# A change to a kernel

A Trainium2 kernel in raw Bass. Each change is traced through the code before it is run; then its result is given, and at the end why.

## The inputs

From the reference program:

~~~python
kernel_name = 'mk_prb_d1_jaxref_r8_e23d6b'
~~~

The reference program's inputs, by name, type and shape:

~~~text
L0_attn_x: float32 [16, 256, 128]
L0_attn_w_q: float32 [128, 128]
L0_attn_s_q: float32 []
L0_attn_b_q: float32 [128]
L0_attn_w_k: float32 [128, 128]
L0_attn_s_k: float32 []
L0_attn_b_k: float32 [128]
L0_attn_w_v: float32 [128, 128]
L0_attn_s_v: float32 []
L0_attn_b_v: float32 [128]
L0_attn_w_o: float32 [128, 128]
L0_attn_s_o: float32 []
L0_attn_b_o: float32 [128]
L0_ffn_k0: bool [256, 512]
L0_ffn_k1: bool [512, 512]
L0_ffn_k2: bool [512, 128]
L0_ffn_s0: float32 []
L0_ffn_s1: float32 []
L0_ffn_s2: float32 []
~~~

## The kernel

This version passes the check below. Parts that the changes do not touch are left out, as marked.

~~~python
import itertools
from contextlib import ExitStack
import concourse.bass as bass
from concourse import mybir
BATCH, SEQ, HID = 16, 256, 128
HEADS, DH = 16, 8
HALF = HEADS // 2
PAIRS = HEADS // 2
FEAT = 512
P = 128
TT = SEQ // P
FB = FEAT // P
QPARTS, KPARTS = 3, 2
ROWS = DH * QPARTS * KPARTS
MROWS = ROWS + QPARTS
TILE = P // 2
COLS = HALF * SEQ
HROWS = QPARTS * HALF
GROUP = 4
GROUPS = HEADS // GROUP
VC = 32
TURN = 32
EPS = 1e-5
EXP_SCALE = float(DH) ** -0.5
X_UP = 2.0 ** 12
W0_DOWN = 2.0 ** -4
W1_DOWN = 2.0 ** -9
XN_MOST = 11.32
K_UP = 2.0 ** 14
FFN_SCALE = 2.0 * 2.0 * 2.0 / (X_UP * W0_DOWN * W1_DOWN)
EXP_LAG = 8
PE_AT = {"maxT0": 5, "maxT1": 9, "o": 22, "q": -10, "l2": -1, "k": -9, "l1_3": -3, "l1_0": -7, "l0a": -10,
         "ctx1": 16, "ctx2": 16, "ctx0": 12, "v": 1, "l1_1": -5, "l1_2": -6, "xT": -13, "l0b": -9}
ACT_AT = {"q_mid": -7, "q": -10, "max0": 5, "v": 1, "ffn": -1, "r1a": -5, "max1": 8, "xT": -13, "r0b": -9,
          "r1b": -3, "r0a": -10, "k": -9}
DVE_AT = {"r0a": -9, "meanvar": -20, "r1b": -2, "r1a": -4, "stats": -22, "turned1": 17, "turned2": 17, "r0b": -8,
          "outs": 22, "back": 20, "rden": 19, "turned0": 13}
POOL_AT = {"q_lo": -6, "k_lo": -8, "split0": 4, "split1": 7, "q_rest": -7, "xT_lo": -11, "norm": -18,
           "xres": -12, "ctxn": 19, "y": 3}
SP_AT = {"rows": -3, "max0": 7, "k_store": -5, "q_store": -4, "x": -24, "out": 24, "max1": 11}
FFN_WORK = ("l0a", "l0b", "l1_0", "l1_1", "l1_2", "l1_3", "l2", "r0a", "r0b", "r1a", "r1b", "ffn", "y")
FFN_LATER = {0: -7, 1: -1, BATCH - 2: 8, BATCH - 1: 8}
INPUT_WORK = ("norm", "xT", "xT_lo")
INPUT_LATER = {1: -22}
LAST_LATER = {"ctx0": 1, "ctx2": 4, "v": 2, "maxT1": -1, "l1_1": -1, "l1_2": 4, "l1_3": 2, "r1b": 2, "l2": 4, "ffn": 4}
LAST_WORK = ("ctx2", "turned2")
FIRST_SLOT = -40
END_SLOT = BATCH * PAIRS + 30
L1_BLOCKS = ("l1_0", "l1_1", "l1_2", "l1_3")
BANK = {"l0a": 0, "l1_0": 0, "maxT0": 0, "maxT1": 1, "xT": 1, "o": 1, "l0b": 1, "v": 1, "k": 2, "l1_2": 2,
        "l2": 3, "q": 3, "ctx0": 3, "ctx1": 3, "ctx2": 2}
def slot_of(table, work, b):
    later = FFN_LATER if work in FFN_WORK else INPUT_LATER if work in INPUT_WORK else {}
    last = LAST_LATER.get(work, 0) if b == BATCH - 1 else 0
    return PAIRS * b + table[work] + later.get(b, 0) + last
def stands(work, b):
    return b == BATCH - 1 or work not in LAST_WORK
def due(table, s):
    return [(work, b) for work in table for b in range(BATCH) if stands(work, b) and slot_of(table, work, b) == s]
def pair_in(s):
    return [divmod(s, PAIRS)] if 0 <= s < PAIRS * BATCH else []
def at_least(eng, sem, v):
    if v > 0:
        eng.wait_ge(sem, v)
def build(nc, x, w4, bqkv, bo, sc7, k0, k1, k2, out):
    f32, bf16, f16, u8 = mybir.dt.float32, mybir.dt.bfloat16, mybir.dt.float16, mybir.dt.uint8
    ALU, ACT, AX = mybir.AluOpType, mybir.ActivationFunctionType, mybir.AxisListType
    q_scratch = nc.dram_tensor("q_scratch", (2, QPARTS, 2 * DH, HALF, SEQ), bf16, kind="Internal").ap()
    k_scratch = nc.dram_tensor("k_scratch", (2, KPARTS, 2 * DH, HALF, SEQ), f16, kind="Internal").ap()
    with ExitStack() as ctx:
        def sb(name, shape, dt):
            return ctx.enter_context(nc.sbuf_tensor(name, shape, dt))
        def sem(name):
            return ctx.enter_context(nc.semaphore(name))
        w_sb = sb("w_sb", [P, 4, HID], f32)
        bqkv_sb = sb("bqkv_sb", [P, 3], f32)
        bo_sb = sb("bo_sb", [P, HID], f32)
# ... lines 78 to 80 left out
        k0_sb = sb("k0_sb", [P, 2, FEAT], u8)
        k1_sb = sb("k1_sb", [P, FB, FEAT], u8)
        k2_sb = sb("k2_sb", [P, FB, HID], u8)
        w0d = sb("w0d", [P, FEAT], f16)
        w0 = sb("w0", [P, FEAT], f16)
        w1 = sb("w1", [P, FB, FEAT], f16)
# ... lines 87 to 100 left out
        stats = sb("stats", [P, TT, 6], f32)
        meanvar = sb("meanvar", [P, TT, 2], f32)
# ... lines 103 to 108 left out
        xres = [sb(f"xres{n}", [P, TT, HID], f32) for n in range(3)]
        xT = [sb(f"xT{n}", [P, SEQ], f32) for n in range(2)]
        xT_hi = [sb(f"xT_hi{n}", [P, SEQ], f16) for n in range(3)]
        xT_lo = [sb(f"xT_lo{n}", [P, SEQ], f16) for n in range(3)]
# ... lines 113 to 123 left out
        r0_hi = sb("r0_hi", [P, FB, SEQ], f16)
        r0_lo = sb("r0_lo", [P, FB, SEQ], f16)
        r1_hi = sb("r1_hi", [P, FB, SEQ], f16)
        r1_lo = sb("r1_lo", [P, FB, SEQ], f16)
        ffn = [sb(f"ffn{n}", [P, TT, HID], f32) for n in range(2)]
# ... lines 129 to 133 left out
        ctxn = sb("ctxn", [P, SEQ // TURN, GROUPS, DH], f32)
        ctxT = sb("ctxT", [P, SEQ], f32)
        outs = [sb(f"outs{n}", [P, TT, HID], f32) for n in range(2)]
        max_pair = ctx.enter_context(nc.psum_tensor("max_pair", [P, 4 * SEQ], f32))
        exp_pair = ctx.enter_context(nc.psum_tensor("exp_pair", [P, 4 * SEQ], f32))
        work = [ctx.enter_context(nc.psum_tensor(f"work{n}", [P, 2 * SEQ], f32)) for n in range(4)]
        def max_banks(b, p):
            return exp_pair if b == 0 and p % 2 else max_pair
        def exp_banks(b, p):
            return max_pair if b == BATCH - 1 and p % 2 else exp_pair
        def psum(name):
            return work[BANK[name]]
        attn_weights_loaded = sem("attn_weights_loaded")
# ... lines 147 to 170 left out
        w0_ready = sem("w0_ready")
        w1_ready = sem("w1_ready")
# ... lines 173 to 181 left out
        xT_psum = sem("xT_psum")
        xT_copied = sem("xT_copied")
        xT_split = sem("xT_split")
        q_psum = sem("q_psum")
        k_psum = sem("k_psum")
        q_scaled = sem("q_scaled")
        k_scaled = sem("k_scaled")
# ... lines 189 to 192 left out
        q_mid_ready = sem("q_mid_ready")
        q_lo_ready = sem("q_lo_ready")
        max_psum = sem("max_psum")
        max_ready = sem("max_ready")
        max_split_step = sem("max_split_step")
        max_part_zeroed = sem("max_part_zeroed")
        max_parts_ready = sem("max_parts_ready")
        maxT_psum = sem("maxT_psum")
        max_rows_ready = sem("max_rows_ready")
        v_psum = sem("v_psum")
        v_ready = sem("v_ready")
        l0_psum = sem("l0_psum")
        r0_hi_ready = sem("r0_hi_ready")
        r0_ready = sem("r0_ready")
        l1_psum = sem("l1_psum")
        r1_hi_ready = sem("r1_hi_ready")
        r1_ready = sem("r1_ready")
        l2_psum = sem("l2_psum")
        ffn_ready = sem("ffn_ready")
        y_ready = sem("y_ready")
        exp_psum = sem("exp_psum")
        probs_ready = sem("probs_ready")
        ctx_psum = sem("ctx_psum")
        ctx_turned = sem("ctx_turned")
        rden_ready = sem("rden_ready")
        ctxn_ready = sem("ctxn_ready")
        ctxT_ready = sem("ctxT_ready")
        o_psum = sem("o_psum")
        out_ready = sem("out_ready")
        N_ATTN_DMAS = 3
        N_FFN_DMAS = 3
        LOADS = 16 * 2 * 2 * KPARTS
        MAX_LOADS = 16 * 2
        block = ctx.enter_context(nc.Block())
        def part_rows(par, part):
            first = par * TILE + part * DH * QPARTS
            return slice(first, first + DH * QPARTS)
        def store_q(eng, b):
            at_least(eng, rows_loaded[(b - 2) % 3], LOADS * ((b - 2) // 3 + 1) if b >= 2 else 0)
            eng.wait_ge(q_hi_ready, b + 1)
            eng.wait_ge(q_mid_ready, b + 1)
            eng.wait_ge(q_lo_ready, b + 1)
            eng.dma_start(q_scratch[b % 2].rearrange("r d e t -> (d e) r t"), q_part[:, :, :]
                          ).then_inc(q_stored[b % 2], 16)
        def store_k(eng, b):
            at_least(eng, rows_loaded[(b - 2) % 3], LOADS * ((b - 2) // 3 + 1) if b >= 2 else 0)
            eng.wait_ge(k_hi_ready, b + 1)
            eng.wait_ge(k_lo_ready, b + 1)
            eng.dma_start(k_scratch[b % 2].rearrange("r d e t -> (d e) r t"), k_part[:, :, :]
                          ).then_inc(k_stored[b % 2], 16)
        def load_k(eng, b):
            eng.wait_ge(k_stored[b % 2], 16 * (b // 2 + 1))
            at_least(eng, exp_psum, PAIRS * (b - 2))
            for par, part in itertools.product(range(2), range(KPARTS)):
                src = k_scratch[b % 2, part, par * DH:(par + 1) * DH].rearrange("d e t -> d (e t)")
                eng.dma_start(k_rows[b % 3][part_rows(par, part), :],
                              src.unsqueeze(1).to_broadcast([DH, QPARTS, COLS])).then_inc(rows_loaded[b % 3], 16)
        def load_q(eng, b):
            eng.wait_ge(q_stored[b % 2], 16 * (b // 2 + 1))
            at_least(eng, exp_psum, PAIRS * (b - 2))
            for par, part in itertools.product(range(2), range(KPARTS)):
                src = q_scratch[b % 2, :, par * DH:(par + 1) * DH].rearrange("r d e t -> d r (e t)")
                eng.dma_start(q_rows[b % 3][part_rows(par, part), :], src).then_inc(rows_loaded[b % 3], 16)
        @block.sync
        def _(sp):
            def load_x(b):
                at_least(sp, xn_ready, b - 1)
                at_least(sp, xres_ready, b - 1)
                sp.dma_start(xin[b % 2][:, :, :], x[b:b + 1, :, :].rearrange("a (t p) c -> p (a t) c", p=P)
                             ).then_inc(x_loaded[b % 2], 16)
            def store_max(b, half):
                sp.wait_ge(max_rows_ready, 2 * b + half + 1)
                for par in range(2):
                    sp.dma_start(q_rows[b % 3][par * TILE + ROWS:par * TILE + MROWS,
                                               half * COLS // 2:(half + 1) * COLS // 2],
                                 max_rows[half][par * HROWS:(par + 1) * HROWS, :]).then_inc(max_rows_loaded[half], 16)
            def store_out(b):
                sp.wait_ge(out_ready, b + 1)
                sp.dma_start(out[b:b + 1, :, :].rearrange("a (t p) c -> p (a t) c", p=P),
                             outs[b % 2][:, :, :]).then_inc(out_stored[b % 2], 16)
            def load_weights():
                u32 = mybir.dt.uint32
                for dst, src, loaded in (
                        (w_sb[:, :, :], w4, attn_weights_loaded),
                        (sc_sb[:, :], sc7.to_broadcast([P, 7]), attn_weights_loaded),
                        (bqkv_sb[:, :], bqkv, attn_weights_loaded),
                        (k0_sb[:, :, :].bitcast(u32), k0.rearrange("(a p) f -> p a f", p=P), ffn_weights_loaded),
                        (k1_sb[:, :, :].bitcast(u32), k1.rearrange("(a p) f -> p a f", p=P), ffn_weights_loaded),
                        (k2_sb[:, :, :].bitcast(u32), k2.rearrange("(a p) f -> p a f", p=P), ffn_weights_loaded),
                        (bo_sb[:, :], bo.to_broadcast([P, HID]), bo_loaded)):
                    sp.dma_start(dst, src).then_inc(loaded, 16)
            load_x(0)
            load_weights()
            load_x(1)
            store_k(sp, 0)
            store_q(sp, 0)
            load_q(sp, 0)
            sp.wait_ge(ones_ready, 3)
            for n in range(3):
                for par in range(2):
                    sp.dma_start(k_rows[n][par * TILE + ROWS:par * TILE + MROWS, :],
                                 ones[:, :].rearrange("r (x t) -> r x t", x=1).to_broadcast([QPARTS, HALF, SEQ])
                                 ).then_inc(ones_loaded, 16)
            for s in range(FIRST_SLOT, END_SLOT):
                for job, b in due(SP_AT, s):
                    if job == "max0":
                        store_max(b, 0)
                    elif job == "max1":
                        store_max(b, 1)
                    elif job == "q_store" and b > 0:
                        store_q(sp, b)
                    elif job == "k_store" and b > 0:
                        store_k(sp, b)
                    elif job == "rows" and b > 0:
                        load_k(sp, b)
                        load_q(sp, b)
                    elif job == "x" and b > 1:
                        load_x(b)
                    elif job == "out":
                        store_out(b)
            for n in range(2):
                sp.wait_ge(out_stored[n], 16 * BATCH // 2)
        def split_xT(engine, eng, b):
            eng.wait_ge(xT_copied, 2 * b + 2)
            at_least(eng, l0_psum, 2 * (b - 2))
            engine.tensor_tensor(xT_lo[b % 3][:, :], xT[b % 2][:, :], xT_hi[b % 3][:, :], ALU.subtract
                                 ).then_inc(xT_split, 1)
        def split_k(engine, eng, b):
            eng.wait_ge(k_hi_ready, b + 1)
            engine.tensor_tensor(k_part[:, 1, :], qk[:, 1, :], k_part[:, 0, :], ALU.subtract).then_inc(k_lo_ready, 1)
        def rest_q(engine, eng, b):
            eng.wait_ge(q_hi_ready, b + 1)
            engine.tensor_tensor(q_rest[:, :], qk[:, 0, :], q_part[:, 0, :], ALU.subtract).then_inc(q_rest_ready, 1)
        def split_q(engine, eng, b):
            eng.wait_ge(q_mid_ready, b + 1)
            engine.tensor_tensor(q_part[:, 2, :], q_rest[:, :], q_part[:, 1, :], ALU.subtract).then_inc(q_lo_ready, 1)
        def split_max(engine, eng, b, half):
# ... lines 330 to 335 left out
            if b == 0:
                eng.wait_ge(max_part_zeroed, 1)
            engine.tensor_copy(part[:, 0], full).then_inc(max_split_step, 1)
            eng.wait_ge(max_split_step, done + 1)
            engine.tensor_tensor(rest, full, part[:, 0], ALU.subtract).then_inc(max_split_step, 1)
            eng.wait_ge(max_split_step, done + 2)
            engine.tensor_copy(part[:, 1], rest).then_inc(max_split_step, 1)
            eng.wait_ge(max_split_step, done + 3)
            engine.tensor_tensor(part[:, 2], rest, part[:, 1], ALU.subtract).then_inc(max_parts_ready, 1)
        @block.gpsimd
        def _(pool):
# ... lines 347 to 354 left out
            def add_residual(b):
                pool.wait_ge(ffn_ready, b + 1)
                pool.wait_ge(xres_ready, b + 1)
                at_least(pool, out_ready, b - 2)
                nc.gpsimd.tensor_tensor(y[b % 3][:, :, :], ffn[b % 2][:, :, :], xres[b % 3][:, :, :], ALU.add
                                        ).then_inc(y_ready, 1)
            def add_bias(b):
                if b == 0:
                    pool.wait_ge(bo_all_ready, 1)
                pool.wait_ge(x_loaded[b % 2], 16 * (b // 2 + 1))
                at_least(pool, y_ready, b - 2)
                nc.gpsimd.tensor_tensor(xres[b % 3][:, :, :], xin[b % 2][:, :, :],
                                        bo_all[:, :, :].to_broadcast([P, TT, HID]), ALU.add).then_inc(xres_ready, 1)
# ... lines 368 to 430 left out
        def _(act):
# ... lines 432 to 439 left out
            def copy_maxima(b, half):
                act.wait_ge(maxT_psum, 2 * b + half + 1)
                at_least(act, max_rows_loaded[half], MAX_LOADS * b)
                src = psum(f"maxT{half}")[:, :].bitcast(bf16)
                nc.scalar.activation(max_rows[half][:, :], src[0:2 * HROWS, 0:P], ACT.Copy
                                     ).then_inc(max_rows_ready, 1)
            def copy_xT(b):
                act.wait_ge(xT_psum, b + 1)
                at_least(act, v_psum, b - 1)
                at_least(act, l0_psum, 2 * (b - 2))
                bank = psum("xT")[:, 0:SEQ]
                nc.scalar.activation(xT[b % 2][:, :], bank, ACT.Copy, scale=X_UP).then_inc(xT_copied, 1)
                nc.scalar.activation(xT_hi[b % 3][:, :], bank, ACT.Copy, scale=X_UP).then_inc(xT_copied, 1)
            def scale_q(b):
                act.wait_ge(q_psum, b + 1)
                at_least(act, q_rest_ready, b)
                nc.scalar.activation(qk[:, 0, :], psum("q")[:, 0:SEQ], ACT.Identity, scale=rows_scale[:, 0:1],
                                     bias=k_bias[:, 0:1]).then_inc(q_scaled, 1)
            def cut_q_hi(b):
                act.wait_ge(q_scaled, b + 1)
                at_least(act, q_stored[(b - 1) % 2], 16 * ((b - 1) // 2 + 1))
                nc.scalar.activation(q_part[:, 0, :], qk[:, 0, :], ACT.Copy).then_inc(q_hi_ready, 1)
            def cut_q_mid(b):
                act.wait_ge(q_rest_ready, b + 1)
                nc.scalar.activation(q_part[:, 1, :], q_rest[:, :], ACT.Copy).then_inc(q_mid_ready, 1)
            def scale_k(b):
                act.wait_ge(k_psum, b + 1)
                at_least(act, k_lo_ready, b)
                nc.scalar.activation(qk[:, 1, :], psum("k")[:, 0:SEQ], ACT.Identity, scale=rows_scale[:, 1:2],
                                     bias=k_bias[:, 1:2]).then_inc(k_scaled, 1)
            def cut_k_hi(b):
                act.wait_ge(k_scaled, b + 1)
                at_least(act, k_stored[(b - 1) % 2], 16 * ((b - 1) // 2 + 1))
                nc.scalar.activation(k_part[:, 0, :], qk[:, 1, :], ACT.Copy).then_inc(k_hi_ready, 1)
            def relu_hi(k, bank, dst, ready):
                nc.scalar.activation(dst[:, 2 * k:2 * k + 2, :].rearrange("p m t -> p (m t)"), bank[:, :],
                                     ACT.Relu).then_inc(ready, 1)
            def relu0(b, k):
                act.wait_ge(l0_psum, 2 * b + k + 1)
                at_least(act, l1_psum, 2 * b)
                relu_hi(k, psum(f"l0{'ab'[k]}"), r0_hi, r0_hi_ready)
            def relu1(b, k):
                act.wait_ge(l1_psum, 2 * b + k + 1)
                at_least(act, l2_psum, b)
                relu_hi(k, psum(f"l1_{2 * k}"), r1_hi, r1_hi_ready)
            def copy_v(b):
                act.wait_ge(v_psum, b + 1)
                at_least(act, ctx_psum, 2 * (b - 1))
                if b == 0:
                    act.wait_ge(v_ones_ready, 2)
                    act.wait_ge(sc_down_ready, 1)
                nc.scalar.activation(
                    v_ext[b % 2][:, :, :, 0:DH],
                    psum("v")[:, 0:TT * HID].rearrange("p (t h d) -> p t h d", t=TT, d=DH), ACT.Copy,
                    scale=sc_down[:, 2:3]).then_inc(v_ready, 1)
            def scale_ffn(b):
                if b == 0:
                    act.wait_ge(ffn_scale_ready, 1)
                act.wait_ge(l2_psum, b + 1)
                at_least(act, y_ready, b - 1)
                nc.scalar.activation(ffn[b % 2][:, :, :].rearrange("p t c -> p (t c)"), psum("l2")[:, 0:TT * HID],
                                     ACT.Copy, scale=ffn_scale[:, :]).then_inc(ffn_ready, 1)
            def second_layer_weights(half):
                blocks = slice(half * FB // 2, (half + 1) * FB // 2)
                act.wait_ge(setup_step, 3)
                act.wait_ge(ffn_weights_loaded, 16 * N_FFN_DMAS)
                nc.scalar.activation(w1[:, blocks, :], k1_sb[:, blocks, :], ACT.Identity, scale=sgn[:, 5:6],
                                     bias=sgn[:, 6:7]).then_inc(w1_ready, 1)
            act.wait_ge(half_ready, 2)
            nc.scalar.activation(table_load[:, :], eps[:, :], ACT.Exp)
            act.wait_ge(attn_weights_loaded, 16 * N_ATTN_DMAS)
            nc.scalar.activation(wk_abs[:, :], w_sb[:, 1, :], ACT.Abs).then_inc(wk_abs_ready, 1)
            act.wait_ge(ones_ready, 2)
            nc.scalar.activation(bv_cols[:, :], ones_sq[:, :], ACT.Copy, scale=bqkv_sb[:, 2:3]
# ... lines 514 to 554 left out
        def _(dve):
            def token_stats(b):
                dve.wait_ge(x_loaded[b % 2], 16 * (b // 2 + 1))
                at_least(dve, meanvar_ready, TT * b)
                for t in range(TT):
                    nc.vector.bn_stats(stats[:, t, :], xin[b % 2][:, t, :]).then_inc(ln_step, 1)
            def mean_and_variance(b):
                dve.wait_ge(ln_step, TT * (b + 1))
                at_least(dve, xn_ready, b)
                for t in range(TT):
                    nc.vector.bn_aggr(meanvar[:, t, :], stats[:, t, :]).then_inc(meanvar_ready, 1)
            def maxima(b, p):
                dve.wait_ge(max_psum, PAIRS * b + p + 1)
                if p % GROUP == 0:
                    at_least(dve, max_parts_ready, 2 * (b - 1) + p // GROUP + 1)
                nc.vector.tensor_reduce(out=neg_max[:, p // GROUP, :, p % GROUP, :],
                                        in_=max_banks(b, p)[:, :].rearrange("p (x q k) -> p x q k", x=2, q=TT),
                                        op=ALU.max, axis=AX.X, negate=True).then_inc(max_ready, 1)
            def turn_context(b, half):
                dve.wait_ge(ctx_psum, 2 * b + half + 1)
                at_least(dve, ctxn_ready, b)
                nc.vector.transpose(turned[:, 2 * half:2 * half + 2, :, :].rearrange("p g b c -> p (g b c)"),
                                    psum("ctx0")[:, :]).then_inc(ctx_turned, 1)
            def denominators(b):
                dve.wait_ge(ctx_turned, 2 * b + 2)
                at_least(dve, ctxn_ready, b)
                nc.vector.reciprocal(rden[:, :, :], turned[:, :, :, DH]).then_inc(rden_ready, 1)
            def turn_last_group(g):
                dve.wait_ge(ctx_psum, 2 * BATCH + g - 2)
                at_least(dve, ctxn_ready, BATCH - 1)
                bank = psum("ctx1" if g == 2 else "ctx2")
                nc.vector.transpose(turned[:, g, :, :].rearrange("p b c -> p (b c)"), bank[:, 0:SEQ]
                                    ).then_inc(ctx_turned, 1)
            def normalise_last(first, n):
                done = 2 * BATCH if first == 0 else 2 * BATCH + 1
                groups = slice(first, first + n)
                dve.wait_ge(ctx_turned, done)
                nc.vector.reciprocal(rden[:, groups, :], turned[:, groups, :, DH]).then_inc(tail_step, 1)
                dve.wait_ge(tail_step, 1 if first == 0 else 2)
                at_least(dve, ctxT_ready, BATCH - 1)
                last = nc.vector.tensor_tensor(
                    ctxn[:, :, groups, :].rearrange("p b g d -> p g b d"), turned[:, groups, :, 0:DH],
                    rden[:, groups, :].unsqueeze(3).to_broadcast([P, n, SEQ // TURN, DH]), ALU.mult)
                if first:
                    last.then_inc(ctxn_ready, 1)
            def turn_back(b):
                dve.wait_ge(ctxn_ready, b + 1)
                at_least(dve, o_psum, b)
                nc.vector.transpose(ctxT[:, :], ctxn[:, :, :, :].rearrange("p b g d -> p (b g d)")
                                    ).then_inc(ctxT_ready, 1)
            def relu_lo(k, bank, hi, lo, ready):
                nc.vector.scalar_tensor_tensor(
                    out=lo[:, 2 * k:2 * k + 2, :].rearrange("p m t -> p (m t)"), in0=bank[:, :], scalar=0.0,
                    in1=hi[:, 2 * k:2 * k + 2, :].rearrange("p m t -> p (m t)"),
                    op0=ALU.max, op1=ALU.subtract).then_inc(ready, 1)
            def rest0(b, k):
                dve.wait_ge(r0_hi_ready, 2 * b + k + 1)
                at_least(dve, l1_psum, 2 * b)
                relu_lo(k, psum(f"l0{'ab'[k]}"), r0_hi, r0_lo, r0_ready)
            def rest1(b, k):
                dve.wait_ge(r1_hi_ready, 2 * b + k + 1)
                at_least(dve, l2_psum, b)
                relu_lo(k, psum(f"l1_{2 * k}"), r1_hi, r1_lo, r1_ready)
            def result(b):
                dve.wait_ge(o_psum, b + 1)
                dve.wait_ge(y_ready, b + 1)
                at_least(dve, out_stored[b % 2], 16 * (b // 2))
                nc.vector.scalar_tensor_tensor(
                    out=outs[b % 2][:, :, :].rearrange("p t c -> p (t c)"), in0=psum("o")[:, 0:TT * HID],
                    scalar=sc_sb[:, 3:4], in1=y[b % 3][:, :, :].rearrange("p t c -> p (t c)"),
                    op0=ALU.mult, op1=ALU.add).then_inc(out_ready, 1)
            def row_scales():
                u32 = mybir.dt.uint32
                sk = sc_sb[:, 1:2]
                nc.vector.tensor_scalar(sc_down[:, :], sc_sb[:, 0:3], 1.0 / X_UP, None, ALU.mult
                                        ).then_inc(sc_down_ready, 1)
                nc.vector.scalar_tensor_tensor(out=k_bias[:, 0:1], in0=bqkv_sb[:, 1:2], scalar=-1.0,
                                               in1=bqkv_sb[:, 1:2], op0=ALU.mult, op1=ALU.max
# ... lines 633 to 667 left out
            def first_layer_weights():
                dve.wait_ge(ffn_weights_loaded, 16 * N_FFN_DMAS)
                nc.vector.tensor_tensor(w0d[:, :], k0_sb[:, 0, :], k0_sb[:, 1, :], ALU.subtract
                                        ).then_inc(setup_step, 1)
                dve.wait_ge(setup_step, 4)
                nc.vector.tensor_scalar(w0[:, :], w0d[:, :], sgn[:, 4:5], None, ALU.mult).then_inc(w0_ready, 1)
            def second_layer_weights(half):
                blocks = slice(half * FB // 2, (half + 1) * FB // 2)
                dve.wait_ge(ffn_weights_loaded, 16 * N_FFN_DMAS)
                nc.vector.tensor_scalar(w1[:, blocks, :], k1_sb[:, blocks, :], sgn[:, 5:6], sgn[:, 6:7],
                                        ALU.mult, ALU.add).then_inc(w1_ready, 1)
            def third_layer_weights():
                nc.vector.scalar_tensor_tensor(out=ffn_scale[:, :], in0=sgn[:, 2:3], scalar=FFN_SCALE,
# ... lines 681 to 686 left out
            def output_bias():
                dve.wait_ge(bias_psum, 1)
                dve.wait_ge(bo_loaded, 16)
                nc.vector.scalar_tensor_tensor(out=bo_all[:, 0, :], in0=exp_pair[:, 2 * SEQ:2 * SEQ + HID],
                                               scalar=sc_sb[:, 3:4], in1=bo_sb[:, :], op0=ALU.mult, op1=ALU.add).then_inc(bo_all_ready, 1)
# ... lines 692 to 696 left out
            for t in range(TT):
                last = nc.vector.tensor_scalar(xn[:, t, :], xin[0][:, t, :], meanvar[:, t, 0:1],
                                               rstd[:, t:t + 1], ALU.subtract, ALU.mult)
            last.then_inc(xn_ready, 1)
            dve.wait_ge(attn_weights_loaded, 16 * N_ATTN_DMAS)
            row_scales()
# ... lines 703 to 713 left out
            for s in range(FIRST_SLOT, END_SLOT):
# ... lines 715 to 718 left out
                for job, b in due(DVE_AT, s):
                    if job == "turned0":
                        turn_context(b, 0)
                    elif job == "turned1" and b < BATCH - 1:
                        turn_context(b, 1)
                    elif job == "rden" and b < BATCH - 1:
                        denominators(b)
                    elif job == "turned1":
                        turn_last_group(2)
                        normalise_last(0, 3)
                    elif job == "turned2":
                        turn_last_group(3)
                        normalise_last(3, 1)
                    elif job == "back":
                        turn_back(b)
                    elif job == "r0a":
                        rest0(b, 0)
                    elif job == "r0b":
                        rest0(b, 1)
                    elif job == "r1a":
                        rest1(b, 0)
                    elif job == "r1b":
                        rest1(b, 1)
                    elif job == "outs":
                        result(b)
                    elif job == "stats" and b > 1:
                        token_stats(b)
                    elif job == "meanvar" and b > 1:
                        mean_and_variance(b)
        @block.tensor
        def _(pe):
            mm = nc.tensor.matmul
            EMPTIED = {"xT": (xT_copied, 2, 2), "q": (q_scaled, 1, 1), "k": (k_scaled, 1, 1),
                       "l0a": (r0_ready, 2, 1), "l0b": (r0_ready, 2, 2), "l1_0": (r1_ready, 2, 1),
                       "l1_2": (r1_ready, 2, 2), "l2": (ffn_ready, 1, 1), "v": (v_ready, 1, 1),
                       "maxT0": (max_rows_ready, 2, 1), "maxT1": (max_rows_ready, 2, 2),
                       "ctx0": (ctx_turned, 2, 1), "ctx1": (ctx_turned, 2, 2), "ctx2": (ctx_turned, 2, 3), "o": (out_ready, 1, 1)}
            EARLY = ("xT", "k", "q")
            def place(work, b):
                early = b == 0 and work in EARLY
                return (early and EARLY.index(work) - 1000 or slot_of(PE_AT, work, b), list(PE_AT).index(work))
            FILLS = [sorted((place(work, b), work, b) for work in BANK if BANK[work] == n for b in range(BATCH) if stands(work, b))
                     for n in range(4)]
            def take_bank(work, b):
                fills = FILLS[BANK[work]]
                at = fills.index((place(work, b), work, b))
                if at:
                    _, before, at_batch = fills[at - 1]
                    emptied, per_batch, k = EMPTIED[before]
                    pe.wait_ge(emptied, per_batch * at_batch + k)
                return psum(work)
            def tile_rows(rows, b, head, lines):
                base, c = head % 2 * TILE, head // 2 * SEQ
                return rows[b % 3][base:base + lines, c:c + SEQ]
            def max_scores(b, p):
                if p == 0:
# ... lines 775 to 778 left out
                if b == 0:
                    at_least(pe, max_ready, p - 1)
                else:
                    pe.wait_ge(max_ready, PAIRS * b + p)
                bank = max_banks(b, p)
                for qt in range(TT):
                    for par in range(2):
                        q, k = (tile_rows(rows, b, 2 * p + par, ROWS) for rows in (q_rows, k_rows))
                        last = mm(bank[:, (2 * par + qt) * SEQ:(2 * par + qt + 1) * SEQ], q[:, qt * P:(qt + 1) * P],
                                  k, start=True, stop=True)
                last.then_inc(max_psum, 1)
            def exp_scores(b, p):
                if p % GROUP == 0:
# ... lines 792 to 801 left out
                for kt in range(TT):
                    for par in range(2):
                        q, k = (tile_rows(rows, b, 2 * p + par, MROWS) for rows in (q_rows, k_rows))
                        last = mm(bank[:, (2 * par + kt) * SEQ:(2 * par + kt + 1) * SEQ], k[:, kt * P:(kt + 1) * P],
                                  q, start=True, stop=True)
                last.then_inc(exp_psum, 1)
            def context(b, half):
                if b == BATCH - 1 and half == 1:
                    last_context(2, "ctx1")
                    return
                pe.wait_ge(probs_ready, PAIRS * b + PAIRS // 2 * (half + 1))
                if half == 0:
                    pe.wait_ge(v_ready, b + 1)
                bank = take_bank(f"ctx{half}", b)
                for g, kt, j in itertools.product(range(2), range(TT), range(GROUP)):
                    head = GROUP * g + j
                    last = mm(bank[VC * j:VC * (j + 1), g * SEQ:(g + 1) * SEQ],
                              v_ext[b % 2][:, kt, HALF * half + head, :], probs[half][:, head, kt, :],
                              start=kt == 0, stop=kt == TT - 1)
                last.then_inc(ctx_psum, 1)
            def last_context(g, name):
                b = BATCH - 1
                pe.wait_ge(probs_ready, PAIRS * b + 2 * (g + 1))
                bank = take_bank(name, b)
                for kt, j in itertools.product(range(TT), range(GROUP)):
                    head = GROUP * g + j
                    last = mm(bank[VC * j:VC * (j + 1), 0:SEQ], v_ext[b % 2][:, kt, head, :],
                              probs[1][:, head % HALF, kt, :], start=kt == 0, stop=kt == TT - 1)
                last.then_inc(ctx_psum, 1)
            def maxima_to_rows(b, half):
                pe.wait_ge(max_parts_ready, 2 * b + half + 1)
                bank = take_bank(f"maxT{half}", b)[:, :].bitcast(bf16)
                nc.tensor.transpose(bank[:, 0:P], max_part[:, half, :], ident16[:, :]).then_inc(maxT_psum, 1)
            def turn_x(b):
                pe.wait_ge(xn_ready, b + 1)
                bank = take_bank("xT", b)
                for t in range(TT):
                    last = nc.tensor.transpose(bank[:, t * P:(t + 1) * P], xn[:, t, :], ident[:, :])
                last.then_inc(xT_psum, 1)
            def project(b, work, n, ready):
                pe.wait_ge(xT_copied, 2 * b + 1)
                bank = take_bank(work, b)
                mm(bank[:, 0:SEQ], w_sb[:, n, :], xT[b % 2][:, :], start=True, stop=True).then_inc(ready, 1)
            def project_v(b):
                bank = take_bank("v", b)
                for t in range(TT):
                    last = mm(bank[:, t * HID:(t + 1) * HID], xT[b % 2][:, t * P:(t + 1) * P], w_sb[:, 2, :],
                              start=True, stop=True)
                last.then_inc(v_psum, 1)
            def layer0(b, k):
                if b == 0:
                    pe.wait_ge(w0_ready, 1)
                pe.wait_ge(xT_split, b + 1)
                bank = take_bank(f"l0{'ab'[k]}", b)
                for m in range(2):
                    c = (2 * k + m) * P
                    for n, part in enumerate((xT_hi, xT_lo)):
                        last = mm(bank[:, m * SEQ:(m + 1) * SEQ], w0[:, c:c + P], part[b % 3][:, :],
                                  start=n == 0, stop=n == 1)
                last.then_inc(l0_psum, 1)
            def layer1(b, m):
                if b == 0:
                    pe.wait_ge(w1_ready, 2)
                bank = take_bank(f"l1_{m}", b) if m % 2 == 0 else psum(f"l1_{m - 1}")
                for kk in range(FB):
                    if kk % 2 == 0:
                        pe.wait_ge(r0_ready, 2 * b + kk // 2 + 1)
                    for n, part in enumerate((r0_hi, r0_lo)):
                        last = mm(bank[:, (m % 2) * SEQ:(m % 2 + 1) * SEQ], w1[:, kk, m * P:(m + 1) * P],
                                  part[:, kk, :], start=kk == n == 0, stop=kk == FB - 1 and n == 1)
                if m % 2:
                    last.then_inc(l1_psum, 1)
            def layer2(b):
                if b == 0:
                    pe.wait_ge(w2_ready, 1)
                bank = take_bank("l2", b)
                for t in range(TT):
                    for kk in range(FB):
                        if kk % 2 == 0:
                            pe.wait_ge(r1_ready, 2 * b + kk // 2 + 1)
                        for n, part in enumerate((r1_hi, r1_lo)):
                            last = mm(bank[:, t * HID:(t + 1) * HID], part[:, kk, t * P:(t + 1) * P], w2[:, kk, :],
                                      start=kk == n == 0, stop=kk == FB - 1 and n == 1)
                last.then_inc(l2_psum, 1)
            def project_out(b):
                pe.wait_ge(ctxT_ready, b + 1)
                bank = take_bank("o", b)
                for t in range(TT):
                    last = mm(bank[:, t * HID:(t + 1) * HID], ctxT[:, t * P:(t + 1) * P], w_sb[:, 3, :],
                              start=True, stop=True)
                last.then_inc(o_psum, 1)
            def keep_warm(n):
                for _ in range(n):
                    nc.tensor.transpose(exp_pair[:, 0:P], ident[:, :], ident[:, :])
            pe.wait_ge(ident_ready, 2)
            keep_warm(16)
            pe.wait_ge(attn_weights_loaded, 16 * N_ATTN_DMAS)
            pe.wait_ge(wk_abs_ready, 1)
            pe.wait_ge(ones_ready, 1)
            mm(exp_pair[:, 0:1], wk_abs[:, :], ones_col[:, :], start=True, stop=True).then_inc(k_sum_psum, 1)
            turn_x(0)
            project(0, "k", 1, k_psum)
            project(0, "q", 0, q_psum)
            pe.wait_ge(bv_cols_ready, 1)
            mm(exp_pair[:, 2 * SEQ:2 * SEQ + HID], bv_cols[:, :], w_sb[:, 3, :], start=True, stop=True).then_inc(bias_psum, 1)
            for s in range(FIRST_SLOT, END_SLOT):
                for b, p in pair_in(s):
                    max_scores(b, p)
                for b, p in pair_in(s - EXP_LAG):
                    exp_scores(b, p)
                for job, b in due(PE_AT, s):
                    if job == "ctx0":
                        context(b, 0)
                    elif job == "ctx1":
                        context(b, 1)
                    elif job == "ctx2":
                        last_context(3, "ctx2")
                    elif job == "maxT0":
                        maxima_to_rows(b, 0)
                    elif job == "maxT1":
                        maxima_to_rows(b, 1)
                    elif job == "xT" and b > 0:
                        turn_x(b)
                    elif job == "q" and b > 0:
                        project(b, "q", 0, q_psum)
                    elif job == "k" and b > 0:
                        project(b, "k", 1, k_psum)
                    elif job == "v":
                        project_v(b)
                    elif job == "o":
                        project_out(b)
                    elif job == "l0a":
                        layer0(b, 0)
                    elif job == "l0b":
                        layer0(b, 1)
                    elif job == "l2":
                        layer2(b)
                    elif job in L1_BLOCKS:
                        layer1(b, L1_BLOCKS.index(job))
def kernel(L0_attn_x, L0_attn_w_q, L0_attn_s_q, L0_attn_b_q, L0_attn_w_k, L0_attn_s_k, L0_attn_b_k,
           L0_attn_w_v, L0_attn_s_v, L0_attn_b_v, L0_attn_w_o, L0_attn_s_o, L0_attn_b_o,
           L0_ffn_k0, L0_ffn_k1, L0_ffn_k2, L0_ffn_s0, L0_ffn_s1, L0_ffn_s2):
    import numpy as np
    import concourse.bacc as bacc
    from concourse.bass_utils import run_bass_kernel_spmd
    def by_parity_dim_head(a):
        a = np.asarray(a)
        return np.moveaxis(a.reshape(a.shape[:-1] + (HALF, 2, DH)), -3, -1).reshape(a.shape)
    def by_tile_group(a):
        a = np.asarray(a)
        return np.swapaxes(a.reshape((GROUPS, GROUP, DH) + a.shape[1:]), 0, 1).reshape(a.shape)
    w4 = np.stack([by_parity_dim_head(np.asarray(L0_attn_w_q).T), by_parity_dim_head(np.asarray(L0_attn_w_k).T),
                   np.asarray(L0_attn_w_v).T, by_tile_group(np.asarray(L0_attn_w_o).T)], axis=1)
    arrays = {
        "x": np.asarray(L0_attn_x),
        "w4": w4,
        "bqkv": np.stack([by_parity_dim_head(L0_attn_b_q), by_parity_dim_head(L0_attn_b_k), by_tile_group(L0_attn_b_v)],
                         axis=1),
        "bo": np.asarray(L0_attn_b_o)[None, :],
        "sc7": np.stack([np.asarray(v).reshape(()) for v in (
            L0_attn_s_q, L0_attn_s_k, L0_attn_s_v, L0_attn_s_o, L0_ffn_s0, L0_ffn_s1, L0_ffn_s2)])[None, :],
        "k0": np.ascontiguousarray(L0_ffn_k0).view(np.uint32),
        "k1": np.ascontiguousarray(L0_ffn_k1).view(np.uint32),
        "k2": np.ascontiguousarray(L0_ffn_k2).view(np.uint32),
    }
    arrays = {n: np.ascontiguousarray(a) for n, a in arrays.items()}
    nc = bacc.Bacc("TRN2", target_bir_lowering=False, num_devices=1)
    args = [nc.dram_tensor(n, a.shape, mybir.dt.from_np(a.dtype), kind="ExternalInput").ap()
            for n, a in arrays.items()]
    out = nc.dram_tensor("out", (BATCH, SEQ, HID), mybir.dt.float32, kind="ExternalOutput").ap()
    build(nc, *args, out)
    r = run_bass_kernel_spmd(nc, [arrays], core_ids=[0])
    return r.results[0]["out"]
~~~

## The check

Each version is built for the chip and then run in the instruction-level simulator with its race detector on. The run must end, and the outputs must be finite and agree with the reference within bounds. A version can fail by a data race, a semaphore race, a deadlock, NaN or inf, wrong values, a read of memory that it has not written, or a refusal by the build. The simulator fills memory that was never written with NaN and refuses most reads of bytes that still belong to an earlier tile. The race detector takes semaphore waits and drains, with what follows from them, as order. Queue order serves between TensorE's matmuls and transposes, except in the row-tile case below; on another engine it does not order a compute instruction's write after an earlier compute instruction's read, whatever the distance. It also counts as data races, when nothing orders them, two engines on one PSUM bank and 32-partition quadrant, reads included; two matmuls from different row tiles of one tiling mode into one bank and quadrant; and two Pool instructions in which different Q7 cores both read or both write the same 16 partitions, the cores being counted from each operand's start partition. A wait on an engine's compute instruction covers its earlier compute instructions. Most reads of SBUF or PSUM bytes last written under another tensor's name are refused, padding included.

## Change 1, to the kernel above

~~~diff
--- before.py
+++ after.py
@@ -29,26 +29,27 @@
 K_UP = 2.0 ** 14
 FFN_SCALE = 2.0 * 2.0 * 2.0 / (X_UP * W0_DOWN * W1_DOWN)
 EXP_LAG = 8
-PE_AT = {"maxT0": 5, "maxT1": 9, "o": 22, "q": -10, "l2": -1, "k": -9, "l1_3": -3, "l1_0": -7, "l0a": -10,
-         "ctx1": 16, "ctx2": 16, "ctx0": 12, "v": 1, "l1_1": -5, "l1_2": -6, "xT": -13, "l0b": -9}
-ACT_AT = {"q_mid": -7, "q": -10, "max0": 5, "v": 1, "ffn": -1, "r1a": -5, "max1": 8, "xT": -13, "r0b": -9,
-          "r1b": -3, "r0a": -10, "k": -9}
-DVE_AT = {"r0a": -9, "meanvar": -20, "r1b": -2, "r1a": -4, "stats": -22, "turned1": 17, "turned2": 17, "r0b": -8,
+PE_AT = {"maxT0": 5, "maxT1": 9, "o": 22, "l2": -1, "qk_0": -10, "qk_1": -9, "l1_3": -3, "l1_0": -7, "l0_0": -10,
+         "ctx1": 16, "ctx2": 16, "ctx0": 12, "v": 1, "l1_1": -6, "l1_2": -5, "xT": -13, "l0_1": -9}
+ACT_AT = {"q_mid": -7, "k": -9, "q": -9, "max0": 5, "v": 1, "ffn": -1, "r1a": -3, "max1": 8, "xT": -13, "r0a": -9,
+          "r0b": -9, "r1b": -3}
+DVE_AT = {"r0a": -8, "meanvar": -20, "r1a": -2, "r1b": -2, "stats": -22, "turned1": 17, "turned2": 17, "r0b": -8,
           "outs": 22, "back": 20, "rden": 19, "turned0": 13}
 POOL_AT = {"q_lo": -6, "k_lo": -8, "split0": 4, "split1": 7, "q_rest": -7, "xT_lo": -11, "norm": -18,
            "xres": -12, "ctxn": 19, "y": 3}
 SP_AT = {"rows": -3, "max0": 7, "k_store": -5, "q_store": -4, "x": -24, "out": 24, "max1": 11}
-FFN_WORK = ("l0a", "l0b", "l1_0", "l1_1", "l1_2", "l1_3", "l2", "r0a", "r0b", "r1a", "r1b", "ffn", "y")
+FFN_WORK = ("l0_0", "l0_1", "l1_0", "l1_1", "l1_2", "l1_3", "l2", "r0a", "r0b", "r1a", "r1b", "ffn", "y")
 FFN_LATER = {0: -7, 1: -1, BATCH - 2: 8, BATCH - 1: 8}
 INPUT_WORK = ("norm", "xT", "xT_lo")
 INPUT_LATER = {1: -22}
-LAST_LATER = {"ctx0": 1, "ctx2": 4, "v": 2, "maxT1": -1, "l1_1": -1, "l1_2": 4, "l1_3": 2, "r1b": 2, "l2": 4, "ffn": 4}
+LAST_LATER = {"ctx0": 1, "ctx2": 4, "v": 2, "maxT1": -1, "l1_2": 1, "l1_3": 2, "r1a": 2, "r1b": 2, "l2": 4, "ffn": 4}
 LAST_WORK = ("ctx2", "turned2")
 FIRST_SLOT = -40
 END_SLOT = BATCH * PAIRS + 30
-L1_BLOCKS = ("l1_0", "l1_1", "l1_2", "l1_3")
-BANK = {"l0a": 0, "l1_0": 0, "maxT0": 0, "maxT1": 1, "xT": 1, "o": 1, "l0b": 1, "v": 1, "k": 2, "l1_2": 2,
+L1_PHASES = ("l1_0", "l1_1", "l1_2", "l1_3")
+BANK = {"l0a": 0, "l1a": 0, "maxT0": 1, "maxT1": 1, "xT": 1, "o": 1, "l0b": 1, "v": 1, "k": 2, "l1b": 2,
         "l2": 3, "q": 3, "ctx0": 3, "ctx1": 3, "ctx2": 2}
+FIRST_FILL = {"l0a": "l0_0", "l0b": "l0_0", "l1a": "l1_0", "l1b": "l1_0", "q": "qk_0", "k": "qk_0"}
 def slot_of(table, work, b):
     later = FFN_LATER if work in FFN_WORK else INPUT_LATER if work in INPUT_WORK else {}
     last = LAST_LATER.get(work, 0) if b == BATCH - 1 else 0
@@ -205,6 +206,9 @@
         r0_hi_ready = sem("r0_hi_ready")
         r0_ready = sem("r0_ready")
         l1_psum = sem("l1_psum")
+        l1_part = sem("l1_part")
+        l0_halved = sem("l0_halved")
+        qk_halved = sem("qk_halved")
         r1_hi_ready = sem("r1_hi_ready")
         r1_ready = sem("r1_ready")
         l2_psum = sem("l2_psum")
@@ -481,7 +485,7 @@
             def relu1(b, k):
                 act.wait_ge(l1_psum, 2 * b + k + 1)
                 at_least(act, l2_psum, b)
-                relu_hi(k, psum(f"l1_{2 * k}"), r1_hi, r1_hi_ready)
+                relu_hi(k, psum(f"l1{'ab'[k]}"), r1_hi, r1_hi_ready)
             def copy_v(b):
                 act.wait_ge(v_psum, b + 1)
                 at_least(act, ctx_psum, 2 * (b - 1))
@@ -614,7 +618,7 @@
             def rest1(b, k):
                 dve.wait_ge(r1_hi_ready, 2 * b + k + 1)
                 at_least(dve, l2_psum, b)
-                relu_lo(k, psum(f"l1_{2 * k}"), r1_hi, r1_lo, r1_ready)
+                relu_lo(k, psum(f"l1{'ab'[k]}"), r1_hi, r1_lo, r1_ready)
             def result(b):
                 dve.wait_ge(o_psum, b + 1)
                 dve.wait_ge(y_ready, b + 1)
@@ -749,12 +753,13 @@
         def _(pe):
             mm = nc.tensor.matmul
             EMPTIED = {"xT": (xT_copied, 2, 2), "q": (q_scaled, 1, 1), "k": (k_scaled, 1, 1),
-                       "l0a": (r0_ready, 2, 1), "l0b": (r0_ready, 2, 2), "l1_0": (r1_ready, 2, 1),
-                       "l1_2": (r1_ready, 2, 2), "l2": (ffn_ready, 1, 1), "v": (v_ready, 1, 1),
+                       "l0a": (r0_ready, 2, 1), "l0b": (r0_ready, 2, 2), "l1a": (r1_ready, 2, 1),
+                       "l1b": (r1_ready, 2, 2), "l2": (ffn_ready, 1, 1), "v": (v_ready, 1, 1),
                        "maxT0": (max_rows_ready, 2, 1), "maxT1": (max_rows_ready, 2, 2),
                        "ctx0": (ctx_turned, 2, 1), "ctx1": (ctx_turned, 2, 2), "ctx2": (ctx_turned, 2, 3), "o": (out_ready, 1, 1)}
-            EARLY = ("xT", "k", "q")
-            def place(work, b):
+            EARLY = ("xT", "qk_0")
+            def place(fill, b):
+                work = FIRST_FILL.get(fill, fill)
                 early = b == 0 and work in EARLY
                 return (early and EARLY.index(work) - 1000 or slot_of(PE_AT, work, b), list(PE_AT).index(work))
             FILLS = [sorted((place(work, b), work, b) for work in BANK if BANK[work] == n for b in range(BATCH) if stands(work, b))
@@ -838,39 +843,70 @@
                 for t in range(TT):
                     last = nc.tensor.transpose(bank[:, t * P:(t + 1) * P], xn[:, t, :], ident[:, :])
                 last.then_inc(xT_psum, 1)
-            def project(b, work, n, ready):
-                pe.wait_ge(xT_copied, 2 * b + 1)
-                bank = take_bank(work, b)
-                mm(bank[:, 0:SEQ], w_sb[:, n, :], xT[b % 2][:, :], start=True, stop=True).then_inc(ready, 1)
+            LO, HI = slice(0, TILE), slice(TILE, P)
+            def project_qk(b, phase):
+                if phase == 0:
+                    pe.wait_ge(xT_copied, 2 * b + 1)
+                    q_bank, k_bank = take_bank("q", b), take_bank("k", b)
+                    mm(q_bank[:, 0:SEQ], w_sb[LO, 0, :], xT[b % 2][LO, :], start=True, stop=False)
+                    mm(k_bank[:, 0:SEQ], w_sb[HI, 1, :], xT[b % 2][HI, :], start=True, stop=False).then_inc(qk_halved, 1)
+                else:
+                    q_bank, k_bank = psum("q"), psum("k")
+                    pe.wait_ge(qk_halved, b + 1)
+                    mm(k_bank[:, 0:SEQ], w_sb[LO, 1, :], xT[b % 2][LO, :], start=False, stop=True).then_inc(k_psum, 1)
+                    mm(q_bank[:, 0:SEQ], w_sb[HI, 0, :], xT[b % 2][HI, :], start=False, stop=True).then_inc(q_psum, 1)
             def project_v(b):
                 bank = take_bank("v", b)
                 for t in range(TT):
                     last = mm(bank[:, t * HID:(t + 1) * HID], xT[b % 2][:, t * P:(t + 1) * P], w_sb[:, 2, :],
                               start=True, stop=True)
                 last.then_inc(v_psum, 1)
-            def layer0(b, k):
-                if b == 0:
-                    pe.wait_ge(w0_ready, 1)
-                pe.wait_ge(xT_split, b + 1)
-                bank = take_bank(f"l0{'ab'[k]}", b)
-                for m in range(2):
+            def layer0_half(b, k, rows, first):
+                bank = psum(f"l0{'ab'[k]}")
+                for m, (n, part) in itertools.product(range(2), enumerate((xT_hi, xT_lo))):
                     c = (2 * k + m) * P
-                    for n, part in enumerate((xT_hi, xT_lo)):
-                        last = mm(bank[:, m * SEQ:(m + 1) * SEQ], w0[:, c:c + P], part[b % 3][:, :],
-                                  start=n == 0, stop=n == 1)
-                last.then_inc(l0_psum, 1)
-            def layer1(b, m):
-                if b == 0:
-                    pe.wait_ge(w1_ready, 2)
-                bank = take_bank(f"l1_{m}", b) if m % 2 == 0 else psum(f"l1_{m - 1}")
-                for kk in range(FB):
-                    if kk % 2 == 0:
+                    yield mm(bank[:, m * SEQ:(m + 1) * SEQ], w0[rows, c:c + P], part[b % 3][rows, :],
+                             start=first and m == n == 0, stop=not first and n == 1, skip_group_check=True)
+            def layer0(b, phase):
+                if phase == 0:
+                    if b == 0:
+                        pe.wait_ge(w0_ready, 1)
+                    pe.wait_ge(xT_split, b + 1)
+                    take_bank("l0a", b)
+                    take_bank("l0b", b)
+                    for _, last in zip(layer0_half(b, 0, LO, True), layer0_half(b, 1, HI, True)):
+                        pass
+                    last.then_inc(l0_halved, 1)
+                else:
+                    pe.wait_ge(l0_halved, b + 1)
+                    for last_a, last_b in zip(layer0_half(b, 0, HI, False), layer0_half(b, 1, LO, False)):
+                        pass
+                    last_a.then_inc(l0_psum, 1)
+                    last_b.then_inc(l0_psum, 1)
+            def layer1_half(b, m, rows, first):
+                bank = psum(f"l1{'ab'[m // 2]}")
+                for kk, (n, part) in itertools.product(range(FB), enumerate((r0_hi, r0_lo))):
+                    if first and kk % 2 == 0 and n == 0:
                         pe.wait_ge(r0_ready, 2 * b + kk // 2 + 1)
-                    for n, part in enumerate((r0_hi, r0_lo)):
-                        last = mm(bank[:, (m % 2) * SEQ:(m % 2 + 1) * SEQ], w1[:, kk, m * P:(m + 1) * P],
-                                  part[:, kk, :], start=kk == n == 0, stop=kk == FB - 1 and n == 1)
-                if m % 2:
-                    last.then_inc(l1_psum, 1)
+                    yield mm(bank[:, (m % 2) * SEQ:(m % 2 + 1) * SEQ], w1[rows, kk, m * P:(m + 1) * P],
+                             part[rows, kk, :], start=first and kk == n == 0, stop=not first and kk == FB - 1 and n == 1)
+            def layer1(b, phase):
+                if phase == 0:
+                    if b == 0:
+                        pe.wait_ge(w1_ready, 2)
+                    take_bank("l1a", b)
+                    take_bank("l1b", b)
+                else:
+                    pe.wait_ge(l1_part, 3 * b + phase)
+                m = phase // 2
+                lower, upper = (LO, HI) if phase % 2 == 0 else (HI, LO)
+                for last_a, last_b in zip(layer1_half(b, m, lower, phase % 2 == 0), layer1_half(b, 2 + m, upper, phase % 2 == 0)):
+                    pass
+                if phase < 3:
+                    last_b.then_inc(l1_part, 1)
+                else:
+                    last_a.then_inc(l1_psum, 1)
+                    last_b.then_inc(l1_psum, 1)
             def layer2(b):
                 if b == 0:
                     pe.wait_ge(w2_ready, 1)
@@ -900,8 +936,8 @@
             pe.wait_ge(ones_ready, 1)
             mm(exp_pair[:, 0:1], wk_abs[:, :], ones_col[:, :], start=True, stop=True).then_inc(k_sum_psum, 1)
             turn_x(0)
-            project(0, "k", 1, k_psum)
-            project(0, "q", 0, q_psum)
+            project_qk(0, 0)
+            project_qk(0, 1)
             pe.wait_ge(bv_cols_ready, 1)
             mm(exp_pair[:, 2 * SEQ:2 * SEQ + HID], bv_cols[:, :], w_sb[:, 3, :], start=True, stop=True).then_inc(bias_psum, 1)
             for s in range(FIRST_SLOT, END_SLOT):
@@ -922,22 +958,22 @@
                         maxima_to_rows(b, 1)
                     elif job == "xT" and b > 0:
                         turn_x(b)
-                    elif job == "q" and b > 0:
-                        project(b, "q", 0, q_psum)
-                    elif job == "k" and b > 0:
-                        project(b, "k", 1, k_psum)
+                    elif job == "qk_0" and b > 0:
+                        project_qk(b, 0)
+                    elif job == "qk_1" and b > 0:
+                        project_qk(b, 1)
                     elif job == "v":
                         project_v(b)
                     elif job == "o":
                         project_out(b)
-                    elif job == "l0a":
+                    elif job == "l0_0":
                         layer0(b, 0)
-                    elif job == "l0b":
+                    elif job == "l0_1":
                         layer0(b, 1)
                     elif job == "l2":
                         layer2(b)
-                    elif job in L1_BLOCKS:
-                        layer1(b, L1_BLOCKS.index(job))
+                    elif job in L1_PHASES:
+                        layer1(b, L1_PHASES.index(job))
 def kernel(L0_attn_x, L0_attn_w_q, L0_attn_s_q, L0_attn_b_q, L0_attn_w_k, L0_attn_s_k, L0_attn_b_k,
            L0_attn_w_v, L0_attn_s_v, L0_attn_b_v, L0_attn_w_o, L0_attn_s_o, L0_attn_b_o,
            L0_ffn_k0, L0_ffn_k1, L0_ffn_k2, L0_ffn_s0, L0_ffn_s1, L0_ffn_s2):
~~~

### Trace

1. The diff, in order.
- Schedule tables: PE gets `qk_0`, `qk_1`, `l0_0`, `l0_1`. The `l1_1`/`l1_2` slots, the ACT/DVE relu slots and the dictionary order change.
- `FFN_WORK`, `LAST_LATER`: new names and shifts.
- `BANK`: l1 becomes `l1a` (bank 0) and `l1b` (bank 2). `maxT0` moves to bank 1.
- `FIRST_FILL` maps fills to phases.
- Three semaphores are added: `l1_part`, `l0_halved`, `qk_halved`.
- `relu1`, `rest1`, `EMPTIED`, `EARLY`, `place`: renames.
- `project_qk`, `layer0`, `layer1`: each product is split into two K=64 row tiles over two banks, in phases.
- Calls and dispatch are renamed.

2. Flags in `project_qk`. Phase 0 writes q from LO rows with `start=True` and k from HI rows with `start=True`, in banks 3 and 2. Phase 1 adds k from LO and q from HI with `start=False`. The bits set in phase 0 make phase 1 add, as the Trainium skill's PSUM page states for a matmul without `first_mm`. LO plus HI covers all 128 rows. The values are sound.

3. Do two row tiles meet in one bank? Phase 0 puts LO in bank 3 and HI in bank 2; phase 1 swaps. `pe.wait_ge(qk_halved, b + 1)` stands between, and the increment is on the last phase 0 matmul, so the wait covers the earlier q matmul too. For b=0 the value is 1, for b=15 it is 16. Closed.

4. Flags in `layer0`. Only `first and m == n == 0` starts. That clears the bits of the whole 2 KiB bank, so m=1 n=0 finds clear bits in columns 256..511 and overwrites; later parts add. Nothing restarts in phase 1. `l0_halved` sits on the last matmul of phase 0, which covers both banks. Phase 1 increments `l0_psum` on `last_a`, then on `last_b`: 2b+1 stands for bank 0 finished, 2b+2 for bank 1. `relu0` waits 2b+k+1, which matches.

5. Flags in `layer1`. Phases 0,1 do m=0 and 2,3 do m=1 (`m = phase // 2`). Phase 2's `start` clears the bank's bits, but the columns of m=0 are complete by then and data is kept. `l1_part` gains 3 per batch; the phases wait 3b+1, 3b+2, 3b+3. For b=0 these are 1, 2, 3; for b=15 they are 46, 47, 48. Each row-tile swap inside a bank is thereby ordered. The `r0_ready` waits at kk=0 and 2 remain in phases 0 and 2, and phases 1 and 3 follow them on the PE queue. Closed.

6. Now a bank is held over several slots, so another question arises: is any fill of the same bank taken between the phases? `take_bank` waits until the preceding fill has been emptied, and emptying needs the last phase. If a fill falls in between on the PE queue, its wait cannot be met.

7. Bank 1, l0b, from `l0_0` to `l0_1` (8b-10, 8b-9, normally). `o` comes at 8b'+22, the same residue 6 as `l0_0`, but precedes it in `PE_AT`, so it takes the bank earlier. maxT0 has residue 5, maxT1 1, xT 3, v 1. Shifted batches: b=0 at -17/-16, b=1 at -3/-2, b=14 at 110/111, b=15 at 118/119; none has another bank 1 fill between. Closed.

8. Banks 0 and 2, l1a and l1b, from `l1_0` to `l1_3`. Batch 0 runs -14..-10, batch 1 runs 0..4, batch 2 runs 9..13. k's `qk_0` for batches 1, 2, 3 is at -2, 6, 14. Batch 15 runs 121, 122, 124, 127, and ctx2 is at 140. No intrusion.

9. Bank 3: q, l2, ctx0, ctx1. q is held from `qk_0` (8b-10) to `qk_1` (8b-9). `l2` is at 8b-1. For batch b+1, `qk_0` is at 8b-2 and `qk_1` at 8b-1, the same slot as l2(b). Within a slot, `due` iterates `for work in table`; the new `PE_AT` begins `"maxT0", "maxT1", "o", "l2", "qk_0", "qk_1"`. So l2(b) runs before `qk_1`(b+1).

10. By hand, with shifts.
- b=0: l2 at -1-7 = -8; `qk_0`(1) at -2. No clash.
- b=1: l2 at 8-1-1 = 6; `qk_0`(2) at 6. l2 stands earlier in the table, so it comes before the phase 0 fill. No clash.
- b=2: l2 at 15; `qk_0`(3) at 24-10 = 14; `qk_1`(3) at 15. The PE order is `qk_0`(3), then l2(2), then `qk_1`(3).

11. What does l2(2) wait for? `place("q", 3)` maps through `FIRST_FILL` to `qk_0`, giving (14, 4). `place("l2", 2)` is (15, 3). ctx0(0) is at 12 and ctx1(0) at 16, so the fill just before l2(2) in bank 3 is q(3). `EMPTIED["q"]` is `(q_scaled, 1, 1)`, so `take_bank` issues `pe.wait_ge(q_scaled, 4)`.

12. Who gives the fourth `q_scaled`? Only `scale_q(3)`, after `act.wait_ge(q_psum, b + 1)`, that is 4. `q_psum` is incremented only by phase 1 of `project_qk`, and its fourth increment is `qk_1`(3), behind the blocked wait on the same PE queue. `scale_q` increments once per batch, so nothing else can supply the value. PE waits on ACT, ACT on PE. The cycle is certain and independent of timing.

13. Does it lie in the former order? There q was one job at slot 14, complete before l2 at 15, so its wait could be met. The split created the cycle.

14. Could anything fail earlier? Slots below 15 use the orders checked in steps 3 to 8, with `maxT0` in bank 1 guarded by `take_bank` and `max_rows_ready`. `relu1` and `rest1` read the renamed banks after `l1_psum`. `max_scores` and `exp_scores` are partly left out; nothing in the diff alters them.

15. Weighing: accumulation flags, row-tile swaps and banks 0 to 2 hold. Bank 3 has a certain cycle at slot 15, l2(2) against `qk_1`(3). No race or wrong value was found before it. The forecast is a hang.

Verdict before the run: it deadlocks (chance of passing: 2 in 100).

### Result

The version deadlocked.

~~~text
DeadlockException: Deadlock detected!
simulate(): machine quiescent with 8 timeline(s) still parked — deadlock:
  Core 0: ACT waits for PE, PE waits for ACT.
  Core 0: ACT is stuck at I-1437 (EventSemaphore, just before kernel.py:472): k_psum (Sem147) is 3 and must be >= 4. PE I-3794 (Matmult, kernel.py:856) would add 1, but comes 17 instructions after I-3773, where PE is stuck; 12 more instructions would add to it.
  Core 0: PE is stuck at I-3773 (EventSemaphore, just before kernel.py:919): q_scaled (Sem148) is 3 and must be >= 4. ACT I-1444 (Activation, kernel.py:460) would add 1, but comes 5 instructions after I-1437, where ACT is stuck; 12 more instructions would add to it.
  Core 0: DVE is stuck at I-2438 (EventSemaphore, just before kernel.py:574): max_psum (Sem156) is 16 and must be >= 17. PE I-3810 (Matmult, kernel.py:792) would add 1, but comes 31 instructions after I-3773, where PE is stuck; 111 more instructions would add to it.
  Core 0: PL is stuck at I-695 (TensorTensor, kernel.py:326): k_hi_ready (Sem150) is 3 and must be >= 4. ACT I-1441 (Activation, kernel.py:477) would add 1, but comes 3 instructions after I-1437, where ACT is stuck; 12 more instructions would add to it.
  Core 0: SP is stuck at I-139 (EventSemaphore, just before kernel.py:245): k_hi_ready (Sem150) is 3 and must be >= 4. ACT I-1441 (Activation, kernel.py:477) would add 1, but comes 3 instructions after I-1437, where ACT is stuck; 12 more instructions would add to it.
~~~

## Trying a fix

Steps 10 to 12 found this fault. PE I-3773 is the take_bank wait of l2(2): q_scaled is 3 and must be 4. ACT I-1437 is scale_k(3), needing k_psum 4 from PE I-3794 in qk_1(3), behind the stuck wait, so scale_q(3) is unreachable.

~~~diff
--- before.py
+++ after.py
@@ -30,5 +30,5 @@
 FFN_SCALE = 2.0 * 2.0 * 2.0 / (X_UP * W0_DOWN * W1_DOWN)
 EXP_LAG = 8
-PE_AT = {"maxT0": 5, "maxT1": 9, "o": 22, "l2": -1, "qk_0": -10, "qk_1": -9, "l1_3": -3, "l1_0": -7, "l0_0": -10,
+PE_AT = {"maxT0": 5, "maxT1": 9, "o": 22, "qk_1": -9, "l2": -1, "qk_0": -10, "l1_3": -3, "l1_0": -7, "l0_0": -10,
          "ctx1": 16, "ctx2": 16, "ctx0": 12, "v": 1, "l1_1": -6, "l1_2": -5, "xT": -13, "l0_1": -9}
 ACT_AT = {"q_mid": -7, "k": -9, "q": -9, "max0": 5, "v": 1, "ffn": -1, "r1a": -3, "max1": 8, "xT": -13, "r0a": -9,
~~~

At slot 15 qk_1(3) now precedes l2(2), so ACT can supply q_scaled 4. At slot 6 l2(1) must still precede qk_0(2), and it does. FILLS takes its ties from l2 and qk_0, whose order stays. Later batches repeat residues 6 and 7; batches 14 and 15 put l2 at 119 and 131, clear of q. The remaining risk is a later race the hang hid, or a left-out wait. Chance of passing: 86 in 100.

The patched version passed the check.

The run confirms that the tie order of slot 15, which recurs for each l2(b) of batches 2 to 13, was the fault and that nothing behind it fails the check; the patched version was not run on a chip. The patch cures the cycle and keeps every row-tile phase. For batches 2 to 13, l2(b) now follows `qk_1`(b+1) in one slot and waits there for the scaled q, with `l0_1`(b+1) behind it on the queue.

## Why change 1 failed

The deciding rule comes from the code: each engine's waits block its later work, so a wait in `take_bank` for a fill to be emptied can be met only if the job that signals that fill stands earlier on the PE queue.

Before the change, q was one job that both took and signalled bank 3. A chip would hang too (not run): the Trainium skill's debugging page names unsatisfiable semaphore waits as a cause of hangs.

The trace in hindsight. The forecast was right. Steps 9 to 12 decided it, and they hold. Recounted: l2(0) is at -8, l2(1) at 6, ctx0(0) at 12, ctx1(0) at 16; the l1 slots of batch 15 are 121, 122, 124 and 127.

Step 12 names `scale_q`(3) as what PE needs, which stands; ACT was stopped one job before it, in `scale_k`(3). Step 14 leans on unprinted parts of `max_scores` and `exp_scores`. The patched version keeps the row-tile phases and passes, which bears out the conclusions of steps 2 to 8 for the simulator only.

To carry over. When one PSUM fill is split into a phase that takes the bank and a later phase that signals it, list every job queued between the two on that engine, same-slot order included, and check that none takes the same bank.
